# Layer-norm scaling in the attention phase reworked to take the reciprocal deviation from PSUM, with the hand-over semaphores to the expert phase and the closing trip's residual store rearranged

A Trainium2 kernel in raw Bass, reviewed for correctness before it was run.

## The reference

~~~python
import numpy as np
import jax
import jax.numpy as jnp
def _softmax(x, axis=-1):
    return jax.nn.softmax(x, axis=axis)
def _gelu(x):
    return jax.nn.gelu(x, approximate=True)
def _silu(x):
    return jax.nn.silu(x)
def _sigmoid(x):
    return jax.nn.sigmoid(x)
def _layernorm(x, axis=-1, eps=1e-05):
    m = jnp.mean(x, axis=axis, keepdims=True)
    v = jnp.var(x, axis=axis, keepdims=True)
    return (x - m) / jnp.sqrt(v + eps)
def _scatter_add(tgt, idx, src, axis=0):
    return tgt.at[idx].add(src)
def _segment_sum(src, seg, n):
    return jax.ops.segment_sum(src, seg, n)
kernel_name = 'mk_flamingo_gated_d1_seqx_r2_091c78'
def setup_inputs(seed: int=0):
    np.random.seed(seed)
    _w = jnp.asarray
    def _rec_inputs():
        import jax
        import jax.numpy as jnp
        _rk = jax.random.key(seed)
        x = -0.0002928 + 1 * jax.random.normal(jax.random.fold_in(_rk, 1), (16, 256, 512), jnp.float32)
        _lenS = 256 - jax.random.randint(jax.random.fold_in(_rk, 7), (16,), 0, max(1, 256 // 4) + 1, jnp.int32)
        _lenS2 = 256 - jax.random.randint(jax.random.fold_in(_rk, 8), (16,), 0, max(1, 256 // 4) + 1, jnp.int32)
        _ctx_1024P = jax.random.normal(jax.random.fold_in(_rk, 11), (16, 16, 512), jnp.float32)
        _ctx_1024c = jax.random.dirichlet(jax.random.fold_in(_rk, 511), 0.3 * jnp.ones((16,), jnp.float32), (16, 256))
        _ctx_1024t = jnp.einsum('bsk,bkd->bsd', _ctx_1024c, _ctx_1024P)
        _ctx_1024t = _ctx_1024t * jax.lax.rsqrt(jnp.mean(jnp.square(_ctx_1024t)) + 1e-12) * 0.953939
        ctx_1024 = -0.000292821 + 1.00034 * (_ctx_1024t + 0.3 * jax.random.normal(jax.random.fold_in(_rk, 611), (16, 256, 512), jnp.float32))
        _g = jax.random.normal(jax.random.fold_in(_rk, 9001), (2, 1), jnp.float32)
        _g = jnp.sign(_g) * jnp.maximum(jnp.abs(_g), 1.0) + (_g == 0) * 1.0
        g_xattn = _g[0]
        g_ffn = _g[1]
        return (x, ctx_1024, g_xattn, g_ffn)
    x, ctx_1024, g_xattn, g_ffn = _rec_inputs()
    def _L0_xattn_setup():
        import jax, jax.numpy as jnp
        import numpy as np
        HIDDEN = 512
        HEADS = 16
        HEAD_DIM = HIDDEN // HEADS
        SCALE = 1.0 / np.sqrt(HEAD_DIM).astype(np.float32)
        key = jax.random.key(seed)
        ks = jax.random.split(key, 8)
        b, t = (2, 1024)
        x = jax.random.normal(ks[0], (b, t, HIDDEN), dtype=jnp.float32)
        context = x
        s = 0.02
        Wq = jax.random.normal(ks[1], (HIDDEN, HIDDEN), dtype=jnp.float32) * s
        Wk = jax.random.normal(ks[2], (HIDDEN, HIDDEN), dtype=jnp.float32) * s
        Wv = jax.random.normal(ks[3], (HIDDEN, HIDDEN), dtype=jnp.float32) * s
        Wo = jax.random.normal(ks[4], (HIDDEN, HIDDEN), dtype=jnp.float32) * s
        bo = jnp.zeros((HIDDEN,), dtype=jnp.float32)
        return {'x': x, 'context': context, 'Wq': Wq, 'Wk': Wk, 'Wv': Wv, 'Wo': Wo, 'bo': bo}
    _L0_xattn_all = _L0_xattn_setup()
    _L0_xattn_in = {k: v for k, v in _L0_xattn_all.items() if k in ('Wq', 'Wk', 'Wv', 'Wo', 'bo')}
    del _L0_xattn_all
    def _L0_ffn_setup():
        import jax, jax.numpy as jnp
        import numpy as np
        TOP_K = 6
        def _glu_mlp(x, wg, wu, wd):
            return jax.nn.silu(x @ wg) * (x @ wu) @ wd
        key = jax.random.key(seed)
        ks = jax.random.split(key, 8)
        B, S, D, E, F, FS = (2, 1024, 512, 8, 256, 512)
        sc = 0.02
        return {'hidden_states': jax.random.normal(ks[0], (B, S, D), jnp.float32), 'router_w': jax.random.normal(ks[1], (D, E), jnp.float32) * sc, 'w_gate': jax.random.normal(ks[2], (E, D, F), jnp.float32) * sc, 'w_up': jax.random.normal(ks[3], (E, D, F), jnp.float32) * sc, 'w_down': jax.random.normal(ks[4], (E, F, D), jnp.float32) * sc, 'ws_gate': jax.random.normal(ks[5], (D, FS), jnp.float32) * sc, 'ws_up': jax.random.normal(ks[6], (D, FS), jnp.float32) * sc, 'ws_down': jax.random.normal(ks[7], (FS, D), jnp.float32) * sc}
    _L0_ffn_all = _L0_ffn_setup()
    _L0_ffn_in = {k: v for k, v in _L0_ffn_all.items() if k in ('router_w', 'w_gate', 'w_up', 'w_down', 'ws_gate', 'ws_up', 'ws_down')}
    del _L0_ffn_all
    return {'x': x, 'ctx_1024': ctx_1024, 'g_xattn': g_xattn, 'g_ffn': g_ffn, 'L0_xattn_Wq': _L0_xattn_in['Wq'], 'L0_xattn_Wk': _L0_xattn_in['Wk'], 'L0_xattn_Wv': _L0_xattn_in['Wv'], 'L0_xattn_Wo': _L0_xattn_in['Wo'], 'L0_xattn_bo': _L0_xattn_in['bo'], 'L0_ffn_router_w': _L0_ffn_in['router_w'], 'L0_ffn_w_gate': _L0_ffn_in['w_gate'], 'L0_ffn_w_up': _L0_ffn_in['w_up'], 'L0_ffn_w_down': _L0_ffn_in['w_down'], 'L0_ffn_ws_gate': _L0_ffn_in['ws_gate'], 'L0_ffn_ws_up': _L0_ffn_in['ws_up'], 'L0_ffn_ws_down': _L0_ffn_in['ws_down']}
def reference(x, ctx_1024, g_xattn, g_ffn, L0_xattn_Wq, L0_xattn_Wk, L0_xattn_Wv, L0_xattn_Wo, L0_xattn_bo, L0_ffn_router_w, L0_ffn_w_gate, L0_ffn_w_up, L0_ffn_w_down, L0_ffn_ws_gate, L0_ffn_ws_up, L0_ffn_ws_down):
    import jax
    import jax.numpy as jnp
    def _L0_xattn_ref(x, context, Wq, Wk, Wv, Wo, bo):
        import jax, jax.numpy as jnp
        import numpy as np
        HIDDEN = 512
        HEADS = 16
        HEAD_DIM = HIDDEN // HEADS
        SCALE = 1.0 / np.sqrt(HEAD_DIM).astype(np.float32)
        b, t, c = x.shape
        kv_t = context.shape[1]
        q = x @ Wq.T
        k = context @ Wk.T
        v = context @ Wv.T
        q = q.reshape(b, t, HEADS, HEAD_DIM).transpose(0, 2, 1, 3)
        k = k.reshape(b, kv_t, HEADS, HEAD_DIM).transpose(0, 2, 1, 3)
        v = v.reshape(b, kv_t, HEADS, HEAD_DIM).transpose(0, 2, 1, 3)
        scores = jnp.einsum('bhqd,bhkd->bhqk', q, k) * SCALE
        causal = jnp.tril(jnp.ones((t, kv_t), dtype=bool))
        scores = jnp.where(causal[None, None, :, :], scores, -jnp.inf)
        probs = jax.nn.softmax(scores, axis=-1)
        y = jnp.einsum('bhqk,bhkd->bhqd', probs, v)
        y = y.transpose(0, 2, 1, 3).reshape(b, t, c)
        return y @ Wo.T + bo
    def _L0_ffn_ref(hidden_states, router_w, w_gate, w_up, w_down, ws_gate, ws_up, ws_down):
        import jax, jax.numpy as jnp
        import numpy as np
        TOP_K = 6
        def _glu_mlp(x, wg, wu, wd):
            return jax.nn.silu(x @ wg) * (x @ wu) @ wd
        B, S, D = hidden_states.shape
        x = hidden_states.reshape(-1, D)
        scores = jax.nn.softmax(x @ router_w, axis=-1)
        topk_w, topk_idx = jax.lax.top_k(scores, TOP_K)
        g = jnp.einsum('td,edf->etf', x, w_gate)
        u = jnp.einsum('td,edf->etf', x, w_up)
        f_all = jnp.einsum('etf,efd->ted', jax.nn.silu(g) * u, w_down)
        picked = jnp.take_along_axis(f_all, topk_idx[:, :, None], axis=1)
        y = jnp.sum(picked * topk_w[:, :, None], axis=1).reshape(B, S, D)
        y = y + _glu_mlp(hidden_states, ws_gate, ws_up, ws_down)
        return y
    x = x + jnp.tanh(g_xattn[0]) * _L0_xattn_ref(_layernorm(x, axis=-1), ctx_1024, L0_xattn_Wq, L0_xattn_Wk, L0_xattn_Wv, L0_xattn_Wo, L0_xattn_bo)
    x = x + jnp.tanh(g_ffn[0]) * _L0_ffn_ref(_layernorm(x, axis=-1), L0_ffn_router_w, L0_ffn_w_gate, L0_ffn_w_up, L0_ffn_w_down, L0_ffn_ws_gate, L0_ffn_ws_up, L0_ffn_ws_down)
    return x
_drawn_inputs = setup_inputs
def setup_inputs(seed=0):
    import zlib
    import numpy as np
    out = dict(_drawn_inputs(seed))
    spreads = {'L0_xattn_bo': (0.0, 0.1)}
    factors = {'L0_xattn_Wq': 8.0,
     'L0_xattn_Wk': 8.0,
     'L0_ffn_router_w': 8.0,
     'L0_ffn_w_gate': 4.748,
     'L0_ffn_w_up': 4.656,
     'L0_ffn_w_down': 4.662,
     'L0_ffn_ws_gate': 4.424,
     'L0_ffn_ws_up': 4.35,
     'L0_ffn_ws_down': 4.345}
    for name, (base, spread) in spreads.items():
        noise = np.random.default_rng([zlib.crc32(name.encode()), seed]).standard_normal(out[name].shape)
        drawn = base * np.exp(spread * noise) if base else spread * noise
        out[name] = jnp.asarray(drawn.astype(out[name].dtype))
    for name, factor in factors.items():
        out[name] = (out[name] * factor).astype(out[name].dtype)
    return out
~~~

## The kernel before

This version passed the check below.

Parts that the change does not touch are left out, as marked.

~~~python
from contextlib import ExitStack
from typing import Callable, NamedTuple
import concourse.bass as bass
from concourse import mybir
F32 = mybir.dt.float32
F32R = mybir.dt.float32r
F16 = mybir.dt.float16
BF16 = mybir.dt.bfloat16
I32 = mybir.dt.int32
ALU = mybir.AluOpType
ACT = mybir.ActivationFunctionType
AX = mybir.AxisListType
P = 128
B, S, D = 16, 256, 512
H = 16
DH = D // H
C = D // P
JH = P // DH
T = S // P
SCALE = float(DH) ** -0.5
EPS = 1e-5
E, F, TOP = 8, 256, 6
NE = E + 2
NEG = -3.0e38
BLK = 512
BT = BLK // P
FC = F // P
RSQRT_MAGIC = float(0x5F3759DF)
DMA = 16
HATS = 4
class At:
# ... lines 32 to 39 left out
    def times(self, c, plus=0):
        fixed = c * self.k + plus
        return fixed if isinstance(self.r, int) else self.r * (c * self.step) + fixed
def wait(eng, sem, value):
    if not isinstance(value, int) or value > 0:
        eng.wait_ge(sem, value)
# ... lines 46 to 52 left out
def newton_rsqrt(pool, chain, passed, count, y, hv, a, made):
    STEPS = 3
# ... lines 55 to 73 left out
class Attended(NamedTuple):
    x1_stored: object
    x1t_stored: object
    x1_made: object
    x_hat_made: object
    hat_t_made: object
    scores_done: object
    o_done: object
    v_done: object
    q_done: object
    xt_done: object
    c_lo_made: object
    max_made: object
    pv_done: object
    early_free: object
class Slots(NamedTuple):
    x: tuple
    x_evac: tuple
    q: tuple
    q_evac: tuple
    v: tuple
    v_evac: tuple
    v_split: tuple
    context: int
    moments: int
    normal: int
class Engines(NamedTuple):
# ... lines 101 to 105 left out
def gated_block(nc, x, ctx_t, g_xattn, g_ffn, wq_t, wk_t, wv_t, wo_t, bo, router, w_gate, w_up, w_down, out):
    with ExitStack() as ctx:
        def sb(name, shape, dt=F32):
            return ctx.enter_context(nc.sbuf_tensor(name, shape, dt))
        ident = sb("ident", [P, P])
        gates, tanh_gates = sb("gates", [P, 2]), sb("tanh_gates", [P, 2])
        x1 = nc.dram_tensor("x1_between", [B * S, D], F32, kind="Internal").ap()
        x1t = nc.dram_tensor("x1_hat_t", [HATS, P, C, S], F32, kind="Internal").ap()
        done = Attended(*(ctx.enter_context(nc.semaphore(n)) for n in Attended._fields))
# ... lines 115 to 140 left out
def attention(nc, ctx, memory, x, ctx_t, g_xattn, g_ffn, wq_t, wk_t, wv_t, wo_t, bo, x1, x1t, done, ident, gates, tanh_gates):
    def sb(name, shape, dt=F32):
        return memory.enter_context(nc.sbuf_tensor(name, shape, dt))
    def psum(name, shape):
        return memory.enter_context(nc.psum_tensor(name, shape, F32))
    def sem(name):
        return ctx.enter_context(nc.semaphore(name))
    WQ, WK, WV, WO = range(4)
    RAW_ORDER = (WK, WV, WQ, WO)
    HD = D // 2
    N_RAW = len(RAW_ORDER) * 2
# ... lines 152 to 166 left out
    with ExitStack() as weights_first:
        raw = [weights_first.enter_context(nc.sbuf_tensor(f"raw{n}", [P, C, HD], F32))[:] for n in range(N_RAW)]
    RING, TURNED, HALVES = 6, 8, 6
# ... lines 170 to 180 left out
    Y_LATE = 2
# ... lines 182 to 188 left out
    row_inv = sb("row_inv", [P, JH, T])
    stats, mv = sb("stats", [P, T, 6]), sb("mv", [P, T, 2])
    var_eps, shifted = sb("var_eps", [P, T]), sb("shifted", [P, T], I32)
    half_var, rstd, newton = sb("half_var", [P, T]), sb("rstd", [P, T]), sb("newton", [P, T])
    stats2, mv2 = sb("stats2", [P, 6]), sb("mv2", [P, 2])
    var_eps2, shifted2 = sb("var_eps2", [P, 1]), sb("shifted2", [P, 1], I32)
    half_var2, rstd2, newton2 = sb("half_var2", [P, 1]), sb("rstd2", [P, 1]), sb("newton2", [P, 1])
    offset2 = sb("offset2", [P, 1])
    bank = [psum(f"bank{i}", [P, D]) for i in range(2)]
    sc_ps = [psum(f"scores{j}", [P, P + 3 * P]) for j in range(JH)]
    y_ps = psum("y_values", [P, T, JH, 2, DH])
    rows_ps = psum("rows_t", [P, D])
    x1_stored, x1t_stored, x1_made, x_hat_made, hat_t_made, scores_done, o_done, v_done = done[:8]
    q_done, xt_done, c_lo_made, max_made, pv_done, early_free = done[8:]
    row_chain, guess2_made, pool_chain2 = sem("row_chain"), sem("guess2_made"), sem("pool_chain2")
    rstd2_made, offset2_made, hat_loaded = sem("rstd2_made"), sem("offset2_made"), sem("hat_loaded")
    raw_loaded = [sem(f"raw_loaded{i}") for i in range(2 * C)]
    small_loaded = sem("small_loaded")
    x_loaded, c_loaded, res_loaded = sem("x_loaded"), sem("c_loaded"), sem("res_loaded")
    ident_made, mask_made, bias_made = sem("ident_made"), sem("mask_made"), sem("bias_made")
    pool_chain, rstd_made, v3_made = sem("pool_chain"), sem("rstd_made"), sem("v3_made")
    res_made = sem("res_made")
    pool_passed, dve_passed, sp_passed = sem("pool_passed"), sem("dve_passed"), sem("sp_passed")
    w_hi_made, tanh_made, c_hi_made = sem("w_hi_made"), sem("tanh_made"), sem("c_hi_made")
    xt_hi_made, q_hi_made, k_hi_made = sem("xt_hi_made"), sem("q_hi_made"), sem("k_hi_made")
    v1_made, v2_made, yt_hi_made = sem("v1_made"), sem("v2_made"), sem("yt_hi_made")
    probs_made, p_hi_made = sem("probs_made"), sem("p_hi_made")
    w_lo_made, guess_made, norm_chain = sem("w_lo_made"), sem("guess_made"), sem("norm_chain")
    xn_made, group_chain = sem("xn_made"), sem("group_chain")
    xt_lo_made, q_lo_made, k_lo_made = sem("xt_lo_made"), sem("q_lo_made"), sem("k_lo_made")
    v_rest_made, p_lo_made = sem("v_rest_made"), sem("p_lo_made")
    yt_lo_made = sem("yt_lo_made")
    y_made = sem("y_made")
    k_done, yt_done, hat_t_done = sem("k_done"), sem("yt_done"), sem("hat_t_done")
    p_turned = [sem(f"p_turned{i}") for i in range(HALVES)]
    p_lo_late = sem("p_lo_late")
    x_v = x.rearrange("(b t p) d -> b p t d", p=P, t=T)
    x1_v = x1.rearrange("(b t p) d -> b p t d", p=P, t=T)
    c_v = ctx_t.rearrange("(c p) (b t) -> b p c t", p=P, b=B)
    w_v = [w.rearrange("(c p) o -> p c o", p=P) for w in (wq_t, wk_t, wv_t, wo_t)]
    PAIR = 2
    def iterations(eng, run):
        for i in range(-1, B + 1):
            run(At(0, 2, i))
    def has(i, ahead):
        return not isinstance(i.r, int) or 0 <= i.k + ahead < B
    def lagging(i, s, lag):
# ... lines 236 to 239 left out
    LATE_HEADS = H * (B - 2) + 8
    SPLIT_LAG, TURN_LAG, PV_LAG = 1, 2, 9
    GROUP_LAG = PV_LAG + 1
    MAXIMA = ((0, 1, 2, 3), (), (), ())
    X_T_LOADS = (1, 4, 6, 8)
    RES_LOAD, X_LOAD, C_LOAD, GATE_LOAD, ROWS_LOAD = 2, 3, 9, 12, 13
    LN_SLOT, XN_SLOT = 7, 11
    K_SLOTS, K_EVAC = (0, 1, 2, 3), (2, 4)
# ... lines 248 to 251 left out
    Y_SLOTS, Y_EVAC = (8, 10), (9, 11)
    O_SLOTS, O_EVAC = ((12, 13), (14, 15)), (14, 15)
    FIRST_XN_SLOT, BIAS_SLOT = 3, 10
    RES_SLOT, MOMENTS_SLOT, STD_SLOT, HAT_SLOT = 6, 0, 2, 6
    HAT_FIRST, HAT_T_SLOT, HAT_T_EVAC = 4, 13, 14
# ... lines 257 to 265 left out
    def probs_of(k, t):
        return probs[k % RING][:, 0:P] if t == 0 else probs[k % RING][:, P:]
    def is_last(i):
        return isinstance(i.r, int) and i.k == B - 1
    def is_end(i):
# ... lines 271 to 275 left out
    W_HI_AT, W_LO_AT = {2: 4, 3: 5, 10: 6, 11: 7}, {5: 4, 6: 5, 11: 6, 13: 7}
    def build(start):
        def sync(sp):
            sp.dma_start(c_in[:], c_v[0]).then_inc(c_loaded, DMA)
            for n in range(N_RAW):
                src = w_v[RAW_ORDER[n // 2]][:, :, (n % 2) * HD:(n % 2 + 1) * HD]
                sp.dma_start(raw[n], src).then_inc(raw_loaded[n], DMA)
                if n == 1:
                    sp.dma_start(x_in[:], x_v[0]).then_inc(x_loaded, DMA)
                    sp.dma_start(gates[:, 0:1], g_xattn.partition_broadcast(P)).then_inc(small_loaded, DMA)
                    sp.dma_start(gates[:, 1:2], g_ffn.partition_broadcast(P)).then_inc(small_loaded, DMA)
                    sp.dma_start(bias[:], bo.partition_broadcast(P)).then_inc(small_loaded, DMA)
            sp.wait_ge(c_lo_made, 1)
            sp.dma_start(c_in[:], c_v[1]).then_inc(c_loaded, DMA)
            def rows_again(k):
                b, t = k // T, k % T
                sp.wait_ge(x1_stored, DMA * (b + 1))
                wait(sp, hat_t_made, k - 1)
                sp.dma_start(x_hat[:, t, :], x1_v[b][:, t, :]).then_inc(hat_loaded, DMA)
            def store_hat(b):
                sp.wait_ge(hat_t_made, T * (b + 1))
                sp.dma_start(x1t[b], x_hat_t[:]).then_inc(x1t_stored, DMA)
            def turn(k):
                wait(sp, pv_done, k - TURNED + 1)
                sp.sem_inc(sp_passed, 1)
                sp.wait_ge(p_lo_made if on_pool(k) else p_lo_late, nth(k) + 1)
                sp.dma_start(turned[k % TURNED][:].rearrange("p x t q -> p (x t) q"), halves[k % HALVES][:].rearrange("p x k -> p (x k)"),
                             transpose=True).then_inc(p_turned[k % HALVES], DMA)
            def run(i):
                n, o, ln = i + 1, i + -1, i + 2
                k = hat_tile(i + -1)
                for s in range(H):
                    if (bh := lagging(i, s, TURN_LAG)):
                        turn(head(*bh))
                    if s == 0 and has(i, -2):
                        sp.wait_ge(x1_made, (i + -2).times(T, T))
                        sp.dma_start(row(x1_v, i + -2), x_res[:]).then_inc(x1_stored, DMA)
                    if s == 2 and k is not None and k % T == T - 1:
                        store_hat(k // T)
                    if s == 1 and is_last(i):
                        sp.wait_ge(v3_made, T * B)
                        sp.wait_ge(scores_done, H * (B - 1))
                        sp.sem_inc(early_free, 1)
                    if s in X_T_LOADS and phase(i) == 0:
                        start.sync(sp, phase(i), X_T_LOADS.index(s))
                    if s == 1 and phase(i) == 2:
                        start.sync(sp, phase(i), 0)
                    if s == RES_LOAD and has(i, -1):
                        wait(sp, x1_stored, o.times(DMA))
                        sp.dma_start(x_res[:], row(x_v, o)).then_inc(res_loaded, DMA)
                    if s == ROWS_LOAD and hat_tile(i + 1) is not None:
                        rows_again(hat_tile(i + 1))
                    if s == X_LOAD and has(i, 2):
                        sp.wait_ge(xt_done, ln.times(T))
                        sp.dma_start(x_in[:], row(x_v, ln)).then_inc(x_loaded, DMA)
                    if s == X_LOAD and phase(i) == 2:
                        start.sync(sp, phase(i), 1)
                    if s == GATE_LOAD and phase(i) == 0:
                        start.sync(sp, phase(i), len(X_T_LOADS))
                    if s == C_LOAD and has(i, 2) and has(i, 0):
                        sp.wait_ge(c_lo_made, ln.times(1))
                        sp.dma_start(c_in[:], row(c_v, ln)).then_inc(c_loaded, DMA)
            iterations(sp, run)
            sp.wait_ge(x1_made, T * B)
            sp.dma_start(x1_v[B - 1], x_res[:]).then_inc(x1_stored, DMA)
        def gpsimd(pool):
            pool.memset(ident[:], 0.0).then_inc(pool_chain, 1)
            pool.memset(mask[:], 0.0).then_inc(pool_chain, 1)
            pool.wait_ge(pool_chain, 2)
            pool.affine_select(out=ident[:], in_=ident[:], compare_op=ALU.not_equal, fill=1.0, base=0,
                               pattern=[[-1, P]], channel_multiplier=1).then_inc(ident_made, 1)
            pool.affine_select(out=mask[:, P:], in_=mask[:, P:], compare_op=ALU.is_ge, fill=NEG, base=0,
                               pattern=[[-1, P]], channel_multiplier=1).then_inc(mask_made, 1)
            NEWTON, ROW_NEWTON = 11, 12
            def inverse_std(ln):
                pool.wait_ge(guess_made, ln.times(1, 1))
                first = 2 + NEWTON * ln.k
                base = 0 if isinstance(ln.r, int) else ln.r * (NEWTON * ln.step)
                newton_rsqrt(pool, pool_chain, pool_passed, [first, base], rstd[:], half_var[:], newton[:], rstd_made)
            def row_inverse_std(k):
                pool.wait_ge(guess2_made, k + 1)
                newton_rsqrt(pool, pool_chain2, pool_passed, [ROW_NEWTON * k, 0], rstd2[:], half_var2[:], newton2[:], rstd2_made)
                pool.wait_ge(rstd2_made, k + 1)
                pool.tensor_tensor(offset2[:], mv2[:, 0:1], rstd2[:], ALU.mult).then_inc(pool_chain2, 1)
                pool.wait_ge(pool_chain2, ROW_NEWTON * (k + 1))
                pool.tensor_scalar(offset2[:], offset2[:], -1.0, None, ALU.mult).then_inc(offset2_made, 1)
            def context_lo(n):
                pool.wait_ge(c_hi_made, n.times(1, 1))
                pool.tensor_tensor(c_lo[:], c_in[:], c_hi[:].bitcast(F32), ALU.subtract).then_inc(c_lo_made, 1)
            def run(i):
                n, o, ln = i + 1, i + -1, i + 2
                for s in range(H):
                    if (bh := lagging(i, s, SPLIT_LAG)) and on_pool(head(*bh)):
                        k = head(*bh)
                        pool.wait_ge(p_hi_made, k + 1)
                        pool.tensor_tensor(halves[k % HALVES][:, 1, :], probs[k % RING][:], halves[k % HALVES][:, 0, :],
                                           ALU.subtract).then_inc(p_lo_made, 1)
                    if s in places(i).v_split and has(i, 1):
                        t, parts = places(i).v_split.index(s), v_parts[n.parity()]
                        pool.wait_ge(v2_made, n.times(T, t + 1))
                        pool.tensor_tensor(parts[:, t, 2, :], v_rest[t][:], parts[:, t, 1, :], ALU.subtract).then_inc(v3_made, 1)
                    if s == places(i).context and has(i, 2):
                        context_lo(ln)
                    if s == BIAS_SLOT and has(i, 0) and not has(i, -1):
                        pool.wait_ge(small_loaded, 3 * DMA)
                        pool.wait_ge(tanh_made, 1)
                        pool.tensor_scalar(bias[:], bias[:], tanh_gates[:, 0:1], None, ALU.mult).then_inc(bias_made, 1)
                        pool.wait_ge(bias_made, 1)
                    if s == RES_SLOT and has(i, -1):
# ... lines 385 to 396 left out
        def scalar(act):
# ... lines 398 to 420 left out
            def run(i):
                n, o, ln = i + 1, i + -1, i + 2
                for s in range(H):
                    if has(i, 1):
# ... lines 425 to 441 left out
                        for slots, hi, done, made in ((places(i).q_evac, q_parts[n.parity()][0], q_done, q_hi_made),
                                                      (K_EVAC, k_parts[n.parity()][0], k_done, k_hi_made)):
                            if s in slots:
                                u = slots.index(s)
                                act.wait_ge(done, n.times(2, u + 1))
                                if u == 0 and n.k == 1:
                                    act.wait_ge(w_lo_made, N_RAW)
                                elif u == 0:
                                    wait(act, scores_done, n.times(H, -H))
                                act.copy(hi[:, PAIR * u:PAIR * (u + 1), :],
                                         bank[u][:].rearrange("p (m t) -> p m t", m=PAIR)).then_inc(made, 1)
                    if s in Y_EVAC and has(i, -1):
                        t = Y_EVAC.index(s)
                        act.wait_ge(yt_done, o.times(T, t + 1))
                        if t == 0 and has(i, 1):
                            act.wait_ge(q_done, n.times(2, 2))
                        elif t == 0:
                            wait(act, o_done, o.times(T))
                        rows_hi(t, rows_ps, yt_hi_made)
                    if (bh := lagging(i, s, SPLIT_LAG)):
# ... lines 462 to 466 left out
                    if has(i, 0):
                        act.wait_ge(max_made, i.times(H, s + 1))
                        for t in range(T):
                            p = probs_of(head(i, s), t)
# ... lines 471 to 484 left out
        def vector(dve):
            NORM_STEPS = 2 * T + 2
            PER_GROUP = 2
            def statistics(ln):
                dve.wait_ge(x_loaded, ln.times(DMA, DMA))
                for t in range(T):
                    dve.bn_stats(stats[:, t, :], x_in[:, t, :]).then_inc(norm_chain, 1)
                dve.wait_ge(norm_chain, ln.times(NORM_STEPS, T))
                wait(dve, xn_made, ln.times(T))
                dve.sem_inc(dve_passed, 1)
                for t in range(T):
                    dve.bn_aggr(mv[:, t, :], stats[:, t, :]).then_inc(norm_chain, 1)
                dve.wait_ge(norm_chain, ln.times(NORM_STEPS, 2 * T))
                dve.tensor_scalar(var_eps[:], mv[:, :, 1], EPS, None, ALU.add).then_inc(norm_chain, 1)
                dve.wait_ge(norm_chain, ln.times(NORM_STEPS, 2 * T + 1))
                dve.tensor_scalar(shifted[:], var_eps[:].bitcast(I32), 1, None,
                                  ALU.logical_shift_right).then_inc(norm_chain, 1)
                dve.tensor_scalar(half_var[:], var_eps[:], -0.5, None, ALU.mult)
                dve.wait_ge(norm_chain, ln.times(NORM_STEPS, 2 * T + 2))
                dve.tensor_scalar(rstd[:].bitcast(I32), shifted[:], -1.0, RSQRT_MAGIC, ALU.mult,
                                  ALU.add).then_inc(guess_made, 1)
            def normalise(ln):
                dve.wait_ge(rstd_made, ln.times(1, 1))
                for t in range(T):
                    dve.tensor_scalar(x_in[:, t, :], x_in[:, t, :], mv[:, t, 0:1], rstd[:, t:t + 1],
                                      ALU.subtract, ALU.mult).then_inc(xn_made, 1)
            def weights_lo(n):
                dve.wait_ge(w_hi_made, n + 1)
                hi, lo = (w_of(k, RAW_ORDER[n // 2])[:, :, (n % 2) * HD:(n % 2 + 1) * HD] for k in range(2))
                dve.tensor_tensor(lo, raw[n], hi.bitcast(F32), ALU.subtract).then_inc(w_lo_made, 1)
            weights_lo(0)
            weights_lo(1)
            statistics(At(0, 2, 0))
            weights_lo(2)
            weights_lo(3)
            dve.wait_ge(mask_made, 1)
            def rows_lo(t, src, made):
                part = slice(t * P, (t + 1) * P)
                dve.tensor_tensor(t_lo[:, :, part], src[:].rearrange("p (c t) -> p c t", c=C),
                                  t_hi[:, :, part].bitcast(F32), ALU.subtract).then_inc(made, 1)
            def close_group(b, g):
                steps = PER_GROUP * (H // JH)
                first, heads = PER_GROUP * g, slice(JH * g, JH * (g + 1))
                dve.wait_ge(pv_done, b.times(H, JH * (g + 1)))
                if b.k == B - 1 and g == H // JH - 1:
                    dve.wait_ge(y_made, H // JH * b.k + g)
                if g in (0, 2):
                    wait(dve, yt_done, b.times(T, -T if g == 0 else 0))
                dve.reciprocal(row_inv[:], row_sum[:, heads, :]).then_inc(group_chain, 1)
                dve.tensor_reduce(y_sum[:], y_ps[:].rearrange("p t h x d -> p (t h) d x"), AX.X,
# ... lines 535 to 537 left out
                dve.tensor_tensor(y[:, part, :, at:at + P].rearrange("p t (h d) -> p t h d", d=DH),
                                  y_sum[:].rearrange("p (t h) d -> p t h d", t=T),
                                  row_inv[:].rearrange("p h t -> p t h").unsqueeze(3).to_broadcast([P, T, JH, DH]),
                                  ALU.mult).then_inc(y_made, 1)
            def residual(o, t):
                dve.wait_ge(o_done, o.times(T, t + 1))
                dve.wait_ge(res_made, o.times(T, t + 1))
                dve.scalar_tensor_tensor(out=x_res[:, t, :], in0=bank[t][:], scalar=tanh_gates[:, 0:1],
                                         in1=x_res[:, t, :], op0=ALU.mult, op1=ALU.add).then_inc(x1_made, 1)
            ROW_STEPS = 4
            def row_moments(k):
                dve.wait_ge(hat_loaded, DMA * (k + 1))
                dve.bn_stats(stats2[:], x_hat[:, k % T, :]).then_inc(row_chain, 1)
                dve.wait_ge(row_chain, ROW_STEPS * k + 1)
                wait(dve, x_hat_made, k)
                dve.bn_aggr(mv2[:], stats2[:]).then_inc(row_chain, 1)
                dve.wait_ge(row_chain, ROW_STEPS * k + 2)
# ... lines 555 to 562 left out
            def run(i):
                n, o, ln = i + 1, i + -1, i + 2
                for s in range(H):
                    for ahead in MAXIMA[s % JH] if has(i, 0) else ():
                        h = s + ahead
                        k = head(i, h)
                        dve.wait_ge(scores_done, k + 1)
                        if k >= RING:
                            dve.wait_ge(p_lo_made if on_pool(k - RING) else p_lo_late, nth(k - RING) + 1)
# ... lines 572 to 624 left out
        def tensor(pe):
            pe.wait_ge(ident_made, 1)
            PASSES = ((0, 0), (1, 0), (0, 1))
            HALF_CHUNKS = (range(0, C // 2), range(C // 2, C))
# ... lines 629 to 646 left out
            def split(mat, first, halves=2):
                wait(pe, w_lo_made, 2 * RAW_ORDER.index(mat) + halves if first else 0)
            def project(m, mat, src, done):
                ins = three_pass(bank[m // PAIR][:, (m % PAIR) * S:(m % PAIR + 1) * S],
                                 weight(mat, m * P, (m + 1) * P), src)
                if m % PAIR == PAIR - 1:
                    ins.then_inc(done, 1)
            def units(i, s):
                n, o = i + 1, i + -1
                first = isinstance(n.r, int) and n.k == 0
                if has(i, 1):
                    if s in K_SLOTS:
                        m = K_SLOTS.index(s)
                        if m == 0:
                            pe.wait_ge(c_lo_made, n.times(1, 1))
                            split(WK, first, 1)
                        elif m == PAIR:
                            split(WK, first)
                        if m % PAIR == 0 and n.k == 1:
                            pe.wait_ge(q_lo_made, m // PAIR + 1)
                        elif m % PAIR == 0 and n.k == 2:
                            pe.wait_ge(v_rest_made, T * (n.k - 1) + m // PAIR + 1)
                        elif m % PAIR == 0:
                            wait(pe, x1_made, T * (n.k - 3) + m // PAIR + 1)
                        project(m, WK, rows(c_hi, c_lo), k_done)
                    if s in places(i).x:
                        t = places(i).x.index(s)
                        pe.wait_ge(xn_made, n.times(T, t + 1))
                        if t == 0 and hat_tile(i + -1) is not None:
                            pe.wait_ge(hat_t_made, hat_tile(i + -1) + 1)
                        if t == 1:
                            pe.wait_ge(xt_lo_made, n.times(T, 1))
                        transpose_rows(lambda c: x_in[:, t, c * P:(c + 1) * P], rows_ps).then_inc(xt_done, 1)
                    if s in places(i).q:
                        m = places(i).q.index(s)
                        if m == 0:
                            split(WQ, first, 1)
                            pe.wait_ge(xt_lo_made, n.times(T, T))
                        elif m == PAIR:
                            split(WQ, first)
# ... lines 687 to 703 left out
                if has(i, -1):
                    if s in Y_SLOTS:
                        t = Y_SLOTS.index(s)
                        if t == 0:
                            pe.wait_ge(y_made, o.times(H // JH, H // JH))
                        if t == 1:
                            pe.wait_ge(yt_lo_made, o.times(T, 1))
                        transpose_rows(lambda c: y_chunk(o, t, c), rows_ps).then_inc(yt_done, 1)
                    for t in range(T):
                        if s in O_SLOTS[t]:
# ... lines 714 to 719 left out
                            elif half == 0:
                                wait(pe, x1_made, o.times(T, t + 1 - T))
                            ins = three_pass(bank[t][:], rows(t_hi, t_lo, tile(t)), weight(WO), HALF_CHUNKS[half])
                            if half == 1:
                                ins.then_inc(o_done, 1)
            def group_scores(i, g):
                q, k = q_parts[i.parity()], k_parts[i.parity()]
                pe.wait_ge(k_lo_made, i.times(2, g // PAIR + 1))
                pe.wait_ge(q_lo_made, i.times(2, g // PAIR + 1))
                wait(pe, max_made, head(i, JH * g))
                for n, (a, b) in enumerate(PASSES):
                    for t in range(T):
                        for j in range(JH):
# ... lines 733 to 735 left out
                            if n == len(PASSES) - 1 and t == T - 1:
                                ins.then_inc(scores_done, 1)
            def group_values(b, g):
                v = v_parts[b.parity()]
                if g == 0:
                    pe.wait_ge(v3_made, b.times(T, T))
                wait(pe, y_made, b.times(H // JH, g))
                for hg in range(JH):
                    h = JH * g + hg
# ... lines 745 to 748 left out
                    for t, blocks in ((0, ((0, 0),)), (1, ((1, 0), (2, 1)))):
                        for n, (blk, key) in enumerate(blocks):
# ... lines 751 to 753 left out
                            ins = pe.matmul(dst, p_lo[:, blk, :], v[:, key, 0:2, col], start=False, stop=(n == len(blocks) - 1))
                    ins.then_inc(pv_done, 1)
            def run(i):
                for s in range(H):
                    if has(i, 0) and s % JH == 0:
                        group_scores(i, s // JH)
                    if (bh := lagging(i, s, PV_LAG)) and bh[1] % JH == 0:
                        group_values(bh[0], bh[1] // JH)
                    units(i, s)
                    if s == HAT_T_SLOT and hat_tile(i) is not None:
                        k = hat_tile(i)
                        pe.wait_ge(x_hat_made, k + 1)
                        transpose_rows(lambda c: x_hat[:, k % T, c * P:(c + 1) * P], rows_ps).then_inc(hat_t_done, 1)
                    if phase(i) == 2:
                        start.tensor(pe, s)
            iterations(pe, run)
        return Engines(sync, gpsimd, scalar, vector, tensor)
    return build
def experts(nc, ctx, x1, x1t, done, router, w_gate, w_up, w_down, out, ident, tanh_gates):
    def sb(name, shape, dt=F32):
        return ctx.enter_context(nc.sbuf_tensor(name, shape, dt))
    def sem(name):
        return ctx.enter_context(nc.semaphore(name))
    QUARTERS, GROUPS = 4, 2
    BLOCKS = QUARTERS * GROUPS
    TILES = GROUPS * BT
    STAGES = QUARTERS * NE
    GATE, UP, DOWN = range(3)
    CH, FH = C // 2, F // 2
    A11, A12, S1, S2, S3, S4, A22 = range(7)
    B11, B21, T1, B22, T2, T3, T4 = range(7)
    PARTS = 7
    ALPHA, BETA, GAMMA, DELTA = range(4)
    PRODUCTS = ((A11, B11, ALPHA), (S2, T2, BETA), (A12, B21, ALPHA), (S1, T1, GAMMA),
                (S3, T3, DELTA), (S4, B22, GAMMA), (A22, T4, DELTA))
    P1, P6, P2, P5, P7, P3, P4 = range(1, 8)
    LAST_USE = {B11: P1, T2: P6, B21: P2, T1: P5, T3: P7, B22: P3, T4: P4}
    C11, C21, C12, C22 = range(4)
    U2, V, SUM22, SUM12, SUM21 = range(1, 6)
    SUMS = 5
    HIDDEN = (C11, C21, C22, C12)
    GATED = (C22, C12, C21)
    x1_stored, x1t_stored, x1_made, x_hat_made, hat_t_made, scores_done, o_done, v_done = done[:8]
    q_done, xt_done, c_lo_made, max_made, pv_done, early_free = done[8:]
    x_t = sb("x_t", [P, GROUPS, C, BLK])
    t_sum = [sb(f"t_sum{i}", [P, CH, BLK]) for i in range(3)]
    w_sums = sb("w_sums", [P, 4, CH, FH])
    g_raw, u_raw = sb("g_raw", [P, C, F]), sb("u_raw", [P, C, F])
    ops_hi, ops_lo = (sb(f"ops_{n}", [P, 2, PARTS, CH, FH], F32R) for n in ("hi", "lo"))
    xo_hi, xo_lo = sb("xo_hi", [P, PARTS, CH, BLK], F32R), sb("xo_lo", [P, PARTS, CH, BLK], F32R)
    with ExitStack() as tables:
        def small(name, shape, dt=F32):
            return tables.enter_context(nc.sbuf_tensor(name, shape, dt))
        r_parts = small("r_parts", [P, 2 * C, 2, E], F32R)
        before = small("before", [P, E, E])
        stats, mv = small("norm_stats", [P, 2, BT, 6]), small("norm_mv", [P, 2, BT, 2])
# ... lines 810 to 817 left out
    R_SUM, R_NEG = slice(C, C + CH), slice(C + CH, 2 * C)
# ... lines 819 to 830 left out
    RING = 4
    dn_ps = [ctx.enter_context(nc.psum_tensor(f"down{i}", [P, D], F32)) for i in range(2)]
    gu_ps = [ctx.enter_context(nc.psum_tensor(f"gate_up{i}", [P, BLK], F32)) for i in range(4)]
    dn_ps += [ctx.enter_context(nc.psum_tensor(f"down{i}", [P, D], F32)) for i in range(2, RING)]
# ... lines 835 to 859 left out
    ROWS_AT = (6, 8)
    LOAD_AT, STATS_AT, NORM_AT = (3, 6), (4, 6), (5, 7)
# ... lines 862 to 886 left out
    USE = ring_uses()
# ... lines 888 to 904 left out
    X_SOURCE = {B11: x_half(X11), B21: x_half(X21), T1: t_sum[0][:], B22: x_half(X22), T2: t_sum[1][:], T3: x_half(X12), T4: t_sum[2][:]}
    XO = (B11, T2, B21, T1, T3, B22, T4)
    ON_POOL = ((B11, T2, B21, T1),) + 3 * ((),)
    X_SUMS = (T1, T2, T3, T4)
    W_PARTS = (slice(A11, A12 + 1), slice(S1, S2 + 1), slice(S3, S4 + 1), slice(A22, A22 + 1))
# ... lines 910 to 960 left out
    NORM_STEPS, NEWTON = 2 * BT + 2, 12
# ... lines 962 to 993 left out
    ROUTE_STEPS = 11
# ... lines 995 to 1052 left out
    PASSES = ((0, 0), (1, 0), (0, 1))
# ... lines 1054 to 1063 left out
    def products(pe, m, which, some=range(7)):
# ... lines 1065 to 1069 left out
        if 0 in some:
# ... lines 1071 to 1075 left out
            else:
                pe.wait_ge(max_made, H * B)
            operand(B11)
            product(pe, j, P1 - 1)
        if 1 in some:
            pe.wait_ge(ops_lo_made, 4 * j + W_C1 + 1)
            wait(pe, sum_made, SUMS * (j - 1) + U2)
            operand(T2)
            product(pe, j, P6 - 1)
# ... lines 1085 to 1088 left out
        if 3 in some:
            wait(pe, sum_made, SUMS * (j - 1) + SUM12)
            operand(T1)
            product(pe, j, P5 - 1)
        if 4 in some:
            pe.wait_ge(ops_lo_made, 4 * j + W_C2 + 1)
            wait(pe, sum_made, SUMS * (j - 1) + SUM21)
            operand(T3)
            product(pe, j, P7 - 1)
# ... lines 1098 to 1106 left out
    def start_sync(sp, phase, part):
        if phase == 0 and part < HATS:
            if part == 0:
                sp.wait_ge(x1t_stored, HATS * DMA)
            elif part == HATS // 2:
                sp.wait_ge(xt_done, T * B)
                sp.wait_ge(c_lo_made, B)
            g, b = divmod(part, 2)
            sp.dma_start(x_t[:, g, :, b * S:(b + 1) * S], x1t[part]).then_inc(x_t_loaded[g], DMA)
        elif phase == 0:
            sp.wait_ge(q_done, 2 * B)
            load_raw(sp, GATE, 0)
            load_raw(sp, UP, 0)
        elif (phase, part) == (2, 0):
            sp.wait_ge(pv_done, H * (B - 1))
            sp.dma_start(r_w[:, 0:C, :], router.rearrange("(c p) e -> p c e", p=P)).then_inc(r_loaded, DMA)
        else:
            sp.wait_ge(ops_lo_made, 4)
            load_raw(sp, GATE, 1)
            sp.wait_ge(pv_done, H * B)
            load_raw(sp, DOWN, 0)
    def start_gpsimd(pool, phase, s):
        if (phase, s) in ((0, 11), (0, 13), (0, 14), (0, 15)):
            x_sum(pool, 0, X_SUMS[max(s - 12, 0)])
        elif (phase, s) == (1, 0):
            weights_sums(pool, 0)
        elif (phase, s) == (1, 3):
            pool.wait_ge(early_free, 1)
            x_lo_by(pool, 0, B11)
        elif (phase, s) == (1, 5):
            pool.wait_ge(pv_done, H * (B - 1))
            pool.memset(before[:], 1.0).then_inc(before_set, 1)
            pool.wait_ge(before_set, 1)
            pool.affine_select(out=before[:], in_=before[:], compare_op=ALU.is_gt, fill=0.0, base=0,
                               pattern=[[1, E], [-1, E]], channel_multiplier=0).then_inc(before_made, 1)
        elif (phase, s) == (1, 7):
            x_lo_by(pool, 0, T2)
        elif (phase, s) == (1, 11):
            x_lo_by(pool, 0, B21)
        elif (phase, s) == (1, 14):
            x_lo_by(pool, 0, T1)
        elif (phase, s) == (2, 2):
            weights_sums(pool, 1)
            pool.wait_ge(r_loaded, DMA)
            pool.tensor_tensor(r_w[:, R_SUM, :], r_w[:, 0:CH, :], r_w[:, CH:C, :], ALU.add).then_inc(r_sums_made, 1)
            pool.tensor_scalar(r_w[:, R_NEG, :], r_w[:, 0:CH, :], -1.0, None, ALU.mult).then_inc(r_sums_made, 1)
    def start_scalar(act, phase, s):
        if (phase, s) == (1, 1):
            act.wait_ge(early_free, 1)
            weights_hi(act, 0, (W_A,))
        elif (phase, s) == (1, 2):
            x_hi(act, 0, B11)
        elif (phase, s) == (1, 4):
            weights_hi(act, 0, (W_C1, W_B))
        elif (phase, s) == (1, 6):
            x_hi(act, 0, T2)
        elif (phase, s) == (1, 9):
            x_hi(act, 0, B21)
        elif (phase, s) == (1, 12):
            x_hi(act, 0, T1)
        elif (phase, s) == (2, 2):
# ... lines 1168 to 1179 left out
    def start_vector(dve, phase, s):
# ... lines 1181 to 1205 left out
        elif (phase, s) == (2, 15):
            weights_lo(dve, 1, W_B)
            dve.wait_ge(r_hi_made, 1)
            dve.tensor_tensor(r_parts[:, :, 1, :], r_w[:], r_parts[:, :, 0, :].bitcast(F32), ALU.subtract).then_inc(r_lo_made, 1)
    def start_tensor(pe, s):
        some = {4: (0, 1), 5: (2, 3), 6: (4,), 9: (5,), 11: (6,)}.get(s)
        if some:
            products(pe, 0, GATE, some)
    def sync(sp):
        LATE = 4
# ... lines 1216 to 1561 left out
def kernel(**inputs):
# ... lines 1563 to 1586 left out
    aps = {k: nc.dram_tensor(f"in_{k}", v.shape, mybir.dt.from_np(v.dtype), kind="ExternalInput").ap() for k, v in arrays.items()}
    out = nc.dram_tensor("out_0", (B * S, D), F32, kind="ExternalOutput").ap()
# ... lines 1589 to 1592 left out
~~~

## The change

The row normalisation of `x_in` now copies `rstd` into the first columns of the `rows_ps` bank and applies mean and deviation in one `scalar_tensor_tensor`, whose second tensor input is a PSUM broadcast. New waits on `hat_t_made` and `xn_made` keep the transposes that share `rows_ps` away from those columns. The relay semaphore `early_free` is dropped: the Pool and Activation queues now wait on `scores_done` and `v3_made` themselves, so SP no longer blocks for them. In the closing trip the x1 store moves from slot 0 to slot 2, so that SP reaches its other work earlier.

~~~diff
--- before.py
+++ after.py
@@ -84,9 +84,9 @@
     xt_done: object
     c_lo_made: object
     max_made: object
     pv_done: object
-    early_free: object
+    v3_made: object
 class Slots(NamedTuple):
     x: tuple
     x_evac: tuple
     q: tuple
@@ -197,17 +197,18 @@
     bank = [psum(f"bank{i}", [P, D]) for i in range(2)]
     sc_ps = [psum(f"scores{j}", [P, P + 3 * P]) for j in range(JH)]
     y_ps = psum("y_values", [P, T, JH, 2, DH])
     rows_ps = psum("rows_t", [P, D])
+    rstd_ps = rows_ps[:, 0:T]
     x1_stored, x1t_stored, x1_made, x_hat_made, hat_t_made, scores_done, o_done, v_done = done[:8]
-    q_done, xt_done, c_lo_made, max_made, pv_done, early_free = done[8:]
+    q_done, xt_done, c_lo_made, max_made, pv_done, v3_made = done[8:]
     row_chain, guess2_made, pool_chain2 = sem("row_chain"), sem("guess2_made"), sem("pool_chain2")
     rstd2_made, offset2_made, hat_loaded = sem("rstd2_made"), sem("offset2_made"), sem("hat_loaded")
     raw_loaded = [sem(f"raw_loaded{i}") for i in range(2 * C)]
     small_loaded = sem("small_loaded")
     x_loaded, c_loaded, res_loaded = sem("x_loaded"), sem("c_loaded"), sem("res_loaded")
     ident_made, mask_made, bias_made = sem("ident_made"), sem("mask_made"), sem("bias_made")
-    pool_chain, rstd_made, v3_made = sem("pool_chain"), sem("rstd_made"), sem("v3_made")
+    pool_chain, rstd_made = sem("pool_chain"), sem("rstd_made")
     res_made = sem("res_made")
     pool_passed, dve_passed, sp_passed = sem("pool_passed"), sem("dve_passed"), sem("sp_passed")
     w_hi_made, tanh_made, c_hi_made = sem("w_hi_made"), sem("tanh_made"), sem("c_hi_made")
     xt_hi_made, q_hi_made, k_hi_made = sem("xt_hi_made"), sem("q_hi_made"), sem("k_hi_made")
@@ -217,9 +218,9 @@
     xn_made, group_chain = sem("xn_made"), sem("group_chain")
     xt_lo_made, q_lo_made, k_lo_made = sem("xt_lo_made"), sem("q_lo_made"), sem("k_lo_made")
     v_rest_made, p_lo_made = sem("v_rest_made"), sem("p_lo_made")
     yt_lo_made = sem("yt_lo_made")
-    y_made = sem("y_made")
+    y_made, rstd_kept = sem("y_made"), sem("rstd_kept")
     k_done, yt_done, hat_t_done = sem("k_done"), sem("yt_done"), sem("hat_t_done")
     p_turned = [sem(f"p_turned{i}") for i in range(HALVES)]
     p_lo_late = sem("p_lo_late")
     x_v = x.rearrange("(b t p) d -> b p t d", p=P, t=T)
@@ -306,17 +307,13 @@
                 k = hat_tile(i + -1)
                 for s in range(H):
                     if (bh := lagging(i, s, TURN_LAG)):
                         turn(head(*bh))
-                    if s == 0 and has(i, -2):
+                    if s == (2 if is_end(i) else 0) and has(i, -2):
                         sp.wait_ge(x1_made, (i + -2).times(T, T))
                         sp.dma_start(row(x1_v, i + -2), x_res[:]).then_inc(x1_stored, DMA)
                     if s == 2 and k is not None and k % T == T - 1:
                         store_hat(k // T)
-                    if s == 1 and is_last(i):
-                        sp.wait_ge(v3_made, T * B)
-                        sp.wait_ge(scores_done, H * (B - 1))
-                        sp.sem_inc(early_free, 1)
                     if s in X_T_LOADS and phase(i) == 0:
                         start.sync(sp, phase(i), X_T_LOADS.index(s))
                     if s == 1 and phase(i) == 2:
                         start.sync(sp, phase(i), 0)
@@ -504,11 +501,15 @@
                 dve.tensor_scalar(rstd[:].bitcast(I32), shifted[:], -1.0, RSQRT_MAGIC, ALU.mult,
                                   ALU.add).then_inc(guess_made, 1)
             def normalise(ln):
                 dve.wait_ge(rstd_made, ln.times(1, 1))
+                wait(dve, hat_t_made, ln.k - 1 - HAT_FIRST - 1)
+                dve.tensor_copy(rstd_ps, rstd[:]).then_inc(rstd_kept, 1)
+                dve.wait_ge(rstd_kept, ln.times(1, 1))
                 for t in range(T):
-                    dve.tensor_scalar(x_in[:, t, :], x_in[:, t, :], mv[:, t, 0:1], rstd[:, t:t + 1],
-                                      ALU.subtract, ALU.mult).then_inc(xn_made, 1)
+                    dve.scalar_tensor_tensor(out=x_in[:, t, :], in0=x_in[:, t, :], scalar=mv[:, t, 0:1],
+                                             in1=rstd_ps[:, t:t + 1].to_broadcast([P, D]), op0=ALU.subtract,
+                                             op1=ALU.mult).then_inc(xn_made, 1)
             def weights_lo(n):
                 dve.wait_ge(w_hi_made, n + 1)
                 hi, lo = (w_of(k, RAW_ORDER[n // 2])[:, :, (n % 2) * HD:(n % 2 + 1) * HD] for k in range(2))
                 dve.tensor_tensor(lo, raw[n], hi.bitcast(F32), ALU.subtract).then_inc(w_lo_made, 1)
@@ -670,9 +671,9 @@
                             wait(pe, x1_made, T * (n.k - 3) + m // PAIR + 1)
                         project(m, WK, rows(c_hi, c_lo), k_done)
                     if s in places(i).x:
                         t = places(i).x.index(s)
-                        pe.wait_ge(xn_made, n.times(T, t + 1))
+                        pe.wait_ge(xn_made, n.times(T, T))
                         if t == 0 and hat_tile(i + -1) is not None:
                             pe.wait_ge(hat_t_made, hat_tile(i + -1) + 1)
                         if t == 1:
                             pe.wait_ge(xt_lo_made, n.times(T, 1))
@@ -762,8 +763,10 @@
                     units(i, s)
                     if s == HAT_T_SLOT and hat_tile(i) is not None:
                         k = hat_tile(i)
                         pe.wait_ge(x_hat_made, k + 1)
+                        if has(i, 2):
+                            pe.wait_ge(xn_made, (i + 2).times(T, T))
                         transpose_rows(lambda c: x_hat[:, k % T, c * P:(c + 1) * P], rows_ps).then_inc(hat_t_done, 1)
                     if phase(i) == 2:
                         start.tensor(pe, s)
             iterations(pe, run)
@@ -793,9 +796,9 @@
     SUMS = 5
     HIDDEN = (C11, C21, C22, C12)
     GATED = (C22, C12, C21)
     x1_stored, x1t_stored, x1_made, x_hat_made, hat_t_made, scores_done, o_done, v_done = done[:8]
-    q_done, xt_done, c_lo_made, max_made, pv_done, early_free = done[8:]
+    q_done, xt_done, c_lo_made, max_made, pv_done, v3_made = done[8:]
     x_t = sb("x_t", [P, GROUPS, C, BLK])
     t_sum = [sb(f"t_sum{i}", [P, CH, BLK]) for i in range(3)]
     w_sums = sb("w_sums", [P, 4, CH, FH])
     g_raw, u_raw = sb("g_raw", [P, C, F]), sb("u_raw", [P, C, F])
@@ -1130,9 +1133,10 @@
             x_sum(pool, 0, X_SUMS[max(s - 12, 0)])
         elif (phase, s) == (1, 0):
             weights_sums(pool, 0)
         elif (phase, s) == (1, 3):
-            pool.wait_ge(early_free, 1)
+            pool.wait_ge(scores_done, H * (B - 1))
+            pool.wait_ge(v3_made, GROUPS * B)
             x_lo_by(pool, 0, B11)
         elif (phase, s) == (1, 5):
             pool.wait_ge(pv_done, H * (B - 1))
             pool.memset(before[:], 1.0).then_inc(before_set, 1)
@@ -1151,9 +1155,10 @@
             pool.tensor_tensor(r_w[:, R_SUM, :], r_w[:, 0:CH, :], r_w[:, CH:C, :], ALU.add).then_inc(r_sums_made, 1)
             pool.tensor_scalar(r_w[:, R_NEG, :], r_w[:, 0:CH, :], -1.0, None, ALU.mult).then_inc(r_sums_made, 1)
     def start_scalar(act, phase, s):
         if (phase, s) == (1, 1):
-            act.wait_ge(early_free, 1)
+            act.wait_ge(scores_done, H * (B - 1))
+            act.wait_ge(v3_made, GROUPS * B)
             weights_hi(act, 0, (W_A,))
         elif (phase, s) == (1, 2):
             x_hi(act, 0, B11)
         elif (phase, s) == (1, 4):
~~~

## The check

The check is the build for the chip, then a run in the instruction-level simulator with its race detector on. The run must end, and the outputs must be finite and agree with the reference within bounds. The ways it can end:

A. it passes
B. a data race: two accesses to the same memory (SBUF, PSUM or DRAM) that nothing orders, a PSUM bank conflict among them
C. a semaphore race: a wait that different increments can meet, or an increment or clear that is not ordered with a wait and can change what the wait sees
D. deadlock or hang: instructions wait on each other for ever, whether the build finds the cycle, the simulator stops, or the run times out
E. NaN or inf turns up in an output or on the way
F. wrong values: finite, but they differ from the reference by more than the check allows
G. a read of memory that was never written or still holds another tile's data, or an access out of bounds
H. the build refuses the kernel: no space, an operand or instruction that the hardware rules do not allow, or a check of the builder such as low-precision accumulation
I. the chip stops the program with an error

## The review, before the run

The riskiest part is `rows_ps`. It already carries the x, y and hat transposes, and it now also carries `rstd_ps = rows_ps[:, 0:T]`.

**PE writes after the new DVE reads.** Both normalising instructions of a batch read `rstd_ps`.
- The x transpose now waits `n.times(T, T)`, so tile 0 cannot overwrite the columns while tile 1 is being normalised.
- The hat transpose at slot 13 waits `xn_made` for `i + 2` when `has(i, 2)`, which covers the normalise of the same trip.
- y transposes of the next trip follow the x transposes on PE.
- These are sufficient.

**DVE copy after earlier users.** In trip i, x and y tiles go through `rows_ps`, and `rows_lo` on DVE reads each one after ACT. `normalise(i+2)` belongs to `XN_SLOT` 11, which is also the second slot of `Y_EVAC`. The copy is safe if it follows `rows_lo(1, …)` in the DVE program. That order is in omitted lines, so some risk of a race remains.

**RAW of the copy.** `rstd_kept` gets one increment per batch, and `ln.times(1, 1)` is k+1, which matches. The next overwrite of `mv` is still behind `xn_made`.

**The hat wait.** The line is `wait(dve, hat_t_made, ln.k - 1 - HAT_FIRST - 1)`.
- `iterations` is fully unrolled with `At(0, 2, i)`, so `ln.k` is the plain batch number. With `HAT_FIRST = 4` the value is `ln.k - 6`.
- The helper `wait` drops values that are not positive, so the low end is handled. Nothing limits the high end.
- The number of hat tiles is fixed by `x1t`, of shape `[HATS, P, C, S]`, and by `store_hat`, which waits `T * (b + 1)`. That is HATS·T = 4·2 = 8 tiles.
- One increment per tile is confirmed by `pe.wait_ge(hat_t_made, hat_tile(i + -1) + 1)` and by `wait(sp, hat_t_made, k - 1)`. The semaphore therefore ends at 8.
- Batch 14 (trip 12) asks for 8, which is met. Batch 15 (trip 13) asks for 9, which nothing supplies.
- Batch 15 must be normalised, because PE waits `xn_made` for 2·16 before its x transpose. The existing PE wait avoids this case by testing `hat_tile(i + -1) is not None`.

DVE would then stop at its normalise in trip 13. The maxima, the group closings and the residuals behind it never run. ACT then stops on `max_made`, and PE, Pool and SP stop as well. This line deserves the least trust.

**Operands.** One PSUM tensor input, one SBUF tensor input and a `[P, 1]` SBUF scalar are within the limit of one PSUM tensor input per Vector instruction given on the Trainium skill's PSUM page. The copy writes fp32 words, and the zero-step broadcast form is already used for `row_inv`.

**Numerics.** Subtract then multiply in fp32 gives the same values as the former `tensor_scalar`.

**`early_free` removal.**
- `scores_done` reaches H·(B−1) = 240 after trip 14.
- `v3_made` gets T per batch, 32 in all. `GROUPS * B` is also 32.
- Pool makes its own last `v3_made` in trip 14, before slot 3 of the last trip, so there is no cycle.
- What is lost is the ordering inherited from SP's queue. The raw weight loads still carry SP's earlier waits on `q_done`, `xt_done` and `c_lo_made`, so this looks covered.

**SP reorder.** In the closing trip the store of batch 14 at slot 2 still precedes the `RES_LOAD` code of the same slot, which waits 15·16 on `x1_stored`. `start.sync` part (2, 0) at slot 1 waits only `pv_done` 240. No cycle follows.

**Space.** No SBUF or PSUM is added. The semaphore count is unchanged: `early_free` is gone and `rstd_kept` is new.

Chances: A 0.12, B 0.10, C 0.02, D 0.70, E 0.01, F 0.02, G 0.01, H 0.02, I 0.00.

Forecast: D

## The result

The version failed with a data race.

~~~text
RaceCondition: Single-core race (core 0)
WRITE(rows_t) without proper synchronization with prior op READ(rows_t) which is DVE instruction #201, but this WRITE is only synchronized with DVE instructions through #199.
Prior Instruction I-8284 : DVE TensorTensor wait:S[yt_hi_made]>=2 out=[dt.float32r@t_lo_set+128:[[1024, 128], [256, 4], [1, 128]]] in=[dt.float32@rows_t_set:[[512, 128], [1, 512]], dt.float32@t_hi_set+128:[[1024, 128], [256, 4], [1, 128]]] op=AluOpType.subtract  update:S[yt_lo_made]++1
Current Instruction I-8286 : DVE TensorCopy wait:S[rstd_made]>=4 out=[dt.float32@rows_t_set:[[512, 128], [1, 2]]] in=[dt.float32@rstd_set:[[2, 128], [1, 2]]]  update:S[rstd_kept]++1
~~~

## The repair

A later version passed the same check. Against the failing version:

~~~diff
--- before.py
+++ after.py
@@ -496,19 +496,20 @@
                 dve.wait_ge(norm_chain, ln.times(NORM_STEPS, 2 * T + 1))
                 dve.tensor_scalar(shifted[:], var_eps[:].bitcast(I32), 1, None,
                                   ALU.logical_shift_right).then_inc(norm_chain, 1)
                 dve.tensor_scalar(half_var[:], var_eps[:], -0.5, None, ALU.mult)
                 dve.wait_ge(norm_chain, ln.times(NORM_STEPS, 2 * T + 2))
                 dve.tensor_scalar(rstd[:].bitcast(I32), shifted[:], -1.0, RSQRT_MAGIC, ALU.mult,
                                   ALU.add).then_inc(guess_made, 1)
             def normalise(ln):
                 dve.wait_ge(rstd_made, ln.times(1, 1))
-                wait(dve, hat_t_made, ln.k - 1 - HAT_FIRST - 1)
+                wait(dve, xt_lo_made, ln.times(T))
+                wait(dve, yt_lo_made, ln.times(T, -2 * T))
                 dve.tensor_copy(rstd_ps, rstd[:]).then_inc(rstd_kept, 1)
                 dve.wait_ge(rstd_kept, ln.times(1, 1))
                 for t in range(T):
                     dve.scalar_tensor_tensor(out=x_in[:, t, :], in0=x_in[:, t, :], scalar=mv[:, t, 0:1],
                                              in1=rstd_ps[:, t:t + 1].to_broadcast([P, D]), op0=ALU.subtract,
                                              op1=ALU.mult).then_inc(xn_made, 1)
             def weights_lo(n):
                 dve.wait_ge(w_hi_made, n + 1)
                 hi, lo = (w_of(k, RAW_ORDER[n // 2])[:, :, (n % 2) * HD:(n % 2 + 1) * HD] for k in range(2))
~~~

## Why

The fault is a DVE write placed after a DVE read of the same PSUM columns with no semaphore between them. The change added `dve.tensor_copy(rstd_ps, rstd[:]).then_inc(rstd_kept, 1)`, where `rstd_ps = rows_ps[:, 0:T]`. That makes DVE a writer of `rows_ps`, which `rows_lo` on the same engine reads. Both are in the tool's message: the prior instruction reads all 512 columns of `rows_t_set`, and the current one writes the first two.

The trip can be counted out. The copy shows `wait:S[rstd_made]>=4`. The source says `ln.times(1, 1)`, so `ln` is batch 3, and with `ln = i + 2` the trip is i = 1. The prior instruction writes `t_lo_set+128`, which is tile t = 1. It waited for `yt_hi_made` at 2, so it belongs to y batch 0, and with `o = i - 1` that is again i = 1. This is `rows_lo` for the second y tile, followed in the DVE program by the copy of the same trip.

Nothing printed ties the two together. The read signals `yt_lo_made`, and no printed DVE wait on that semaphore stands before the copy.
- `rstd_made` comes from Pool after `guess_made`, a chain that does not contain this read.
- The new line `wait(dve, hat_t_made, ln.k - 1 - HAT_FIRST - 1)` evaluates to 3 − 1 − 4 − 1 = −3. The helper emits nothing for a value that is not positive, and the copy is printed with its `rstd_made` wait alone.
- Even a positive value would count hat tiles of an earlier trip, not the y read of this one.

The tool therefore finds DVE synchronised through #199, while the read is #201. Which instruction #199 is, the message does not say.

In the repair, `wait(dve, yt_lo_made, ln.times(T, -2 * T))` cures the reported pair. For batch 3 it asks for 2·3 − 4 = 2, the value the reported read brings about. In general it asks for T·i, which is every y tile through `o`. It is a real order, because the increment is attached to the reading instruction.

`wait(dve, xt_lo_made, ln.times(T))` asks for T·(i + 2), which is every x tile through `n`. It orders the x reads in the same way. It also stands in for the dropped hat wait: where `hat_tile(i + -1)` exists, PE waits for it on `hat_t_made` before the first x transpose. Whether the x reads without that line would have been reported is not settled. The tool named only the y pair, and no run had one line without the other.

Removing the `hat_t_made` wait is a separate matter. For batch 15 it asked for 9. `x1t` has `HATS` = 4 blocks and `store_hat` waits `T * (b + 1)`, which suggests only 8 increments. No run reached that trip with the wait in place, and `hat_tile` is not printed. A later hang is therefore plausible but not shown.

The rest of the change needed no repair. The removal of `early_free`, the SP store at slot 2, the PE waits on `xn_made` and the PSUM broadcast operand all stand unaltered in the version that passed.

## On a chip

Probably only the checker objects, although no chip run is shown. The read streams columns 0 to 511 in order, so the two overwritten columns are consumed first; of the Trainium skill's pages, "TensorE: Matmul & The Clock Gate" calls the Vector queue strict FIFO, and "VectorE: DVE Perf Modes" reports stale data between consecutive Vector instructions for reads after writes. Neither page promises safety for a write after a read.

## The review in hindsight

The review went to the right buffer and pair, then rested the case on "The copy is safe if it follows `rows_lo(1, …)` in the DVE program." That takes program order on one engine as an order between two accesses, and this step was not questioned; the review left some risk of a race because the program order itself was in omitted lines. The copy did follow the read, and the race was reported all the same.

The printed code already spoke against the assumption. `statistics` has `wait(dve, xn_made, ln.times(T))` before `bn_aggr` overwrites `mv`, which in the printed code only DVE itself reads, last in its own normalise. `row_moments` has `wait(dve, x_hat_made, k)` in the corresponding place, although there Pool reads `mv2` too. The review even cited the first of these: "The next overwrite of `mv` is still behind `xn_made`."

The remark "so the low end is handled" may well hold for hat tiles, since `HAT_FIRST` is 4. But no value of that wait covers the y reads, and the review did not ask which wait did.

The forecast was D, from a wait for 9 at batch 15. That trip comes long after trip 1, where the race stopped the run, so the hang was never tested. B was given 0.10.

## What to carry to other kernels

When a change makes an engine write a buffer that the same engine reads elsewhere, look for a wait that covers that reading instruction, or an explicit drain, between the two; here program order did not satisfy the race detector. Evaluate every new guard at the first trips with real numbers, since a helper that drops values that are not positive leaves those trips without that guard. Check also that the guards count every reader of the buffer up to the write, the last one in the current trip included, and not just some other user of it.
